# A change to a kernel

A Trainium2 kernel in raw Bass. Each change is traced through the code before it is run; then its result is given, and at the end why.

## The inputs

From the reference program:

~~~python
kernel_name = 'mk_cond_resid_d4_seqx_r8_5b4a4c'
~~~

The reference program's inputs, by name, type and shape:

~~~text
x: float32 [8, 128, 512]
itok_B_0_15: int32 [8]
itok_B_0_7: int32 [8]
itok_B_0_4: int32 [8]
itok_B_2_6: int32 [8]
L0_cond_weight: float32 [16, 512, 512]
L1_cond_W: float32 [512, 512]
L1_cond_Wr: float32 [8, 512]
L1_cond_A: float32 [8, 16, 512]
L1_cond_B: float32 [8, 512, 16]
L2_cond_weight: float32 [512, 512]
L2_cond_bias: float32 [512]
L2_cond_lora_A: float32 [5, 512, 32]
L2_cond_lora_B: float32 [512, 32]
L3_cond_W_gate: float32 [1376, 512]
L3_cond_W_up: float32 [1376, 512]
L3_cond_W_down: float32 [512, 1376]
L3_cond_A_gate: float32 [1, 16, 16, 512]
L3_cond_B_gate: float32 [1, 16, 1376, 16]
L3_cond_A_up: float32 [1, 16, 16, 512]
L3_cond_B_up: float32 [1, 16, 1376, 16]
L3_cond_A_down: float32 [1, 16, 16, 1376]
L3_cond_B_down: float32 [1, 16, 512, 16]
~~~

## The kernel

This version passes the check below. Parts that the changes do not touch are left out, as marked.

~~~python
from contextlib import ExitStack
import concourse.bass as bass
from concourse import mybir
F32 = mybir.dt.float32
F32R = mybir.dt.float32r
I32 = mybir.dt.int32
U32 = mybir.dt.uint32
ALU = mybir.AluOpType
ACT = mybir.ActivationFunctionType
P = 128
B, S, D = 8, 128, 512
C = D // P
T = B * S
H = 2
HB = B // H
HT = T // H
E, R = 8, 16
ER = E * R
TM1 = ER + E
R2 = 32
RG = 2 * R
FC = 11
LANG_BIAS = 5.0
SCALING1 = 2.0
SCALING = 0.5
BANK = 512
KC = C - 1
WARM_UP = 9
W0_RING = 3
ACT_RING = 8
PAIRS = FC // 2
STEPS = 2 * PAIRS + 1
A11, A12, A22, S1, S2, S3, S4 = range(7)
def bass_four_residual_layers(nc, xT, ids0, ids1, ids2, ids3, w0, w1, aw1, b1, w2, a2, b2, bias2,
                              wgu, agu, sel, bgu, wd, ad, bd, out):
    ctx = ExitStack()
    with ctx:
        base = (nc.sbuf_base + 31) // 32 * 32
        def at(name, off, shape, dt=F32):
            return nc.alloc_sbuf_tensor_at(name, [P, *shape], dt, offset=base + off)
        KB = 1024
# ... lines 42 to 83 left out
        tx = [at(f"tx{i}", o_act + (52 + 4 * i) * KB, [HB, 2, S]) for i in range(4)]
        s_tmp = at("s_tmp", o_ad + 6 * KB, [4, 2, P])
        part = [[at(f"part{g}_{k}", o_act + (72 + 8 * g + 2 * k) * KB, [HT]) for k in range(4)] for g in range(2)]
        act_f = at("act_f", o_act + 24 * KB, [FC, T])
        ad_raw = at("ad_raw", o_ad, [B, FC, R])
        td_st = at("td_st", o_act + 68 * KB, [T], F32R)
        td_sb = at("td_sb", o_wgu + 12 * KB, [H, S])
        td_sel = at("td_sel", o_ad + 10 * KB, [2, P])
# ... lines 92 to 99 left out
        def own(name, shape, dt=F32):
            n = 4
            for k in shape:
                n *= k
            t = at(name, m[0], shape, dt)
            m[0] += (n + 31) // 32 * 32
            return t
# ... lines 107 to 129 left out
        bank = [ctx.enter_context(nc.psum_tensor(f"bank{i}", [P, BANK], F32)) for i in range(8)]
        def sem(name):
            return ctx.enter_context(nc.semaphore(name))
# ... lines 133 to 138 left out
        agu_in, sel_in = sem("agu_in"), sem("sel_in")
        wgu_in = [sem(f"wgu_in{i}") for i in range(4)]
        bgu_in = sem("bgu_in")
        ad_in, bd_in = sem("ad_in"), sem("bd_in")
        wd_in = [sem(f"wd_in{o}") for o in range(C)]
        out_sent = sem("out_sent")
        const_step, ident_ready, masks_ready, iota_ready = (sem(n) for n in (
            "const_step", "ident_ready", "masks_ready", "iota_ready"))
        t3_zeroed, td_zeroed = sem("t3_zeroed"), sem("td_zeroed")
        td_sel_step, td_banks_zeroed = sem("td_sel_step"), sem("td_banks_zeroed")
        x0_hi, x0_lo = sem("x0_hi"), sem("x0_lo")
        w0_raw_used, l0_tm, l0_tr = sem("w0_raw_used"), sem("l0_tm"), sem("l0_tr")
        l1_tm, l1_tr = sem("l1_tm"), sem("l1_tr")
        l2_tm, l3_tm, t2_done, t3_done = sem("l2_tm"), sem("l3_tm"), sem("t2_done"), sem("t3_done")
        main_done = sem("main_done")
        p1_done, p5_done, p6_done, p7_done = sem("p1_done"), sem("p5_done"), sem("p6_done"), sem("p7_done")
# ... lines 155 to 157 left out
        xt_formed, xt_hi, xt_lo = sem("xt_formed"), sem("xt_hi"), sem("xt_lo")
        s_formed, wc_hi, wc_lo = sem("s_formed"), sem("wc_hi"), sem("wc_lo")
        wd_hi, wd_lo = sem("wd_hi"), sem("wd_lo")
        td_tm, td_done, down_done = sem("td_tm"), sem("td_done"), sem("down_done")
# ... lines 162 to 164 left out
        x_hi, t2_hi, t3_copied, t3_hi = sem("x_hi"), sem("t2_hi"), sem("t3_copied"), sem("t3_hi")
# ... lines 166 to 174 left out
        t2_lo, t3_lo = sem("t2_lo"), sem("t3_lo")
# ... lines 176 to 178 left out
        def w0_landed(b):
            return 16 * (b // W0_RING + (b % W0_RING > 0))
        def number(l, h, o):
            return 8 * (l - 1) + C * h + o
        def x_splits(l, h, o):
            return number(l, h, o) + 1 - (2 if (l, h) == (2, 1) else 0)
        def thin1_bank(h, j):
            return bank[4 + j if h == 0 else j]
        def by_batch(tokens):
            return tokens.rearrange("p (b s) -> p b s", s=S)
        def x_f_tokens(o, cols):
            return x_f[:, cols.start // S:cols.stop // S, o]
        splits = [f"w1_{o}" for o in range(C)] + ["b1", "a2"] + [f"w2_{o}" for o in range(C)] + ["b2"]
        nth = {name: i + 1 for i, name in enumerate(splits)}
        def split_views(name):
            if name == "b1":
                return b1_raw[:], b1_hl[:, 0], b1_hl[:, 1]
            if name == "a2":
                return a2_raw[:], a2_hl[:, :, :, 0], a2_hl[:, :, :, 1]
            if name == "b2":
                return b2_raw[:], b2_st[:], None
            raw, hl = (w1_raw, w1_hl) if name[1] == "1" else (w2_raw, w2_hl)
            o = int(name[3:])
            return raw[:, o], hl[:, 0, o], hl[:, 1, o]
# ... lines 203 to 207 left out
        def t3_block(h, g, par):
            rows = slice(64 * par, 64 * par + 64)
            dst = t3_st[rows, g, h * HT:(h + 1) * HT].rearrange("p (q b s) -> p q b s", b=2, s=S)
            src = t3_bank(h, g)[rows, 0:2 * S].rearrange("p (q s) -> p q s", s=S)
            return dst[:, :, par], src
        def t3_bank(h, g):
            return bank[((7, 6), (3, 7))[h][g]]
        def td_block(h, par):
            rows = slice(64 * par, 64 * par + 64)
            dst = td_st[rows, h * HT:(h + 1) * HT].rearrange("p (q b s) -> p q b s", b=2, s=S)
            src = bank[6 + h][rows, 0:2 * S].rearrange("p (q s) -> p q s", s=S)
            return dst[:, :, par], src
        DOWN_PIECES = [(o, slice(h * HT, (h + 1) * HT)) for h in range(H) for o in range(C)][:-1]
        DOWN_PIECES += [(C - 1, slice(first, first + 2 * S)) for first in (T - 4 * S, T - 2 * S)]
        def down_bank(o, cols):
            last = o == C - 1 and cols.start == T - 2 * S
            return bank[0 if last else (o if cols.start < HT else 4 + o)][:, cols.start % HT:(cols.stop - 1) % HT + 1]
        def rows_of(n):
            if n == STEPS - 1:
                return (0, 0), (0, 1)
            return (n // 2 * 2 + 1, n % 2), (n // 2 * 2 + 2, n % 2)
        F_ORDER = [*range(1, FC), 0]
        def raw_slot(fc):
            return F_ORDER.index(fc) % 4
        def raw_uses(fc):
            return F_ORDER.index(fc) // 4 + 1
        def wgu_block(n, i, first, end):
            fc, g = rows_of(n)[i]
            return wgu_raw[raw_slot(fc)][:, first:end, g]
        def bgu_views(n, i):
            raw = bgu_raw[:, 0, :, i] if n == STEPS - 1 else bgu_raw[:, i, :, n % 2]
            return raw, bgu_st[1 - i][:, :, n % 2]
        def bgu_count(n, i):
            return 2 * n + i + 1
        def parts(n, k):
            return 4 * (n // 2) + k + 1
        def c_place(k):
            return k // 2, k % 2
        def wc_views(n, part_of):
            w = wc[1 - n % 2]
            if part_of == 0:
                src, rows = wgu_block(n, 0, 0, C).rearrange("p (k c) m -> p k c m", k=2), slice(A11, A12 + 1)
            elif part_of == 1:
                src, rows = s_tmp[:], slice(S1, S4 + 1)
            else:
                src, rows = wgu_block(n, 1, 2, C).unsqueeze(1), slice(A22, A22 + 1)
            return src, w[:, 0, rows], w[:, 1, rows]
        def xt_views(k):
            return [v.rearrange("p c (b s) -> p b c s", s=S) for v in xt_place(k)]
        def xt_place(k):
            return [xb[:, i, 0:2, HT:T] if k == 0 else xt[k - 1][:, i] for i in range(2)]
        def act_piece(i):
            return F_ORDER[i % FC], slice(i // FC * HT, (i // FC + 1) * HT)
        PIECES = H * FC
        C_PART = (0, 2, 3, 1)
        block = ctx.enter_context(nc.Block())
        @block.sync
        def _(sp):
            def ids_of(src, last):
                _, ids = nc.values_load_multi_w_load_instructions(
                    src[0:1, 0:B], engines=[mybir.EngineType.SP], min_val=0, max_val=last,
                    skip_runtime_bounds_check_because="each id only forms the DRAM address of a transfer, "
                                                      "and the transfer checks that address itself")
                return ids
# ... lines 272 to 305 left out
            for b in range(B):
                sp.dma_start(agu_raw[:, b], agu[adapter3[b]]).then_inc(agu_in, 16)
            def load_wgu(fc):
                sp.dma_start(wgu_raw[raw_slot(fc)][:], wgu[fc]).then_inc(wgu_in[raw_slot(fc)], 16)
            def load_bgu(p):
                for b in range(B):
                    rows = slice(64 * (b % 2), 64 * (b % 2) + 64)
                    if p < PAIRS:
                        f1 = 2 * p + 1
                        sp.dma_start(bgu_raw[rows, :, b // 2],
                                     bgu[adapter3[b], f1:f1 + 2].rearrange("f r n -> r f n")).then_inc(bgu_in, 16)
                    else:
                        sp.dma_start(bgu_raw[rows, 0, b // 2], bgu[adapter3[b], 0]).then_inc(bgu_in, 16)
            sp.wait_ge(w12_lo, nth["w2_3"])
# ... lines 320 to 323 left out
            load_wgu(4)
            sp.wait_ge(l2_tm, 2)
            for b in range(B):
                sp.dma_start(ad_raw[:, b], ad[adapter3[b]]).then_inc(ad_in, 16)
            for p in range(1, PAIRS + 1):
                sp.wait_ge(bgu_ready, bgu_count(2 * p - 1, 1))
                load_bgu(p)
                if p < PAIRS:
                    sp.wait_ge(wc_lo, 3 * 2 * p)
                    for fc in F_ORDER[2 * p + 2:2 * p + 4]:
                        load_wgu(fc)
            sp.wait_ge(bgu_ready, bgu_count(STEPS - 1, 1))
            sp.wait_ge(wc_lo, 3 * STEPS)
            for o in range(C):
                sp.dma_start(wd_raw[:, o], wd[o]).then_inc(wd_in[o], 16)
            sp.wait_ge(c22_ready, STEPS)
            for b in range(B):
                rows = slice(64 * (b % 2), 64 * (b % 2) + 64)
                sp.dma_start(bd_raw[rows, b // 2], bd[adapter3[b]]).then_inc(bd_in, 16)
            for i, (o, cols) in enumerate(DOWN_PIECES):
                sp.wait_ge(x3_sum, i + 1)
                sp.dma_start(out[o, :, cols].rearrange("p (b s) -> p b s", s=S), x_f_tokens(o, cols)).then_inc(out_sent, 16)
            sp.wait_ge(out_sent, 16 * len(DOWN_PIECES))
        @block.gpsimd
        def _(pool):
            pool.memset(ident[:], 0.0).then_inc(const_step, 1)
            pool.wait_ge(const_step, 1)
            pool.affine_select(out=ident[:], in_=ident[:], compare_op=ALU.not_equal, fill=1.0, base=0,
                               pattern=[[-1, P]], channel_multiplier=1).then_inc(ident_ready, 1)
            pool.iota(iota_e[:], [[1, E]], base=0, channel_multiplier=0,
                      allow_small_or_imprecise_dtypes=True).then_inc(iota_ready, 1)
            pool.wait_ge(l0_tr, B)
            pool.wait_ge(w12_lo, nth["a2"])
            pool.wait_ge(main_done, 8)
            pool.memset(t3_sel[:], 0.0).then_inc(t3_sel_step, 1)
            pool.wait_ge(t3_sel_step, 1)
            pool.wait_ge(sel_in, 16)
            for g in range(2):
                for j in range(HB):
                    rows = slice(32 * j, 32 * j + 32)
                    first = 64 * (j % 2)
                    pool.tensor_copy(t3_sel[rows, g, j // 2, first:first + 64],
                                     sel_raw[rows, g * P:g * P + 64]).then_inc(t3_sel_step, 1)
                pool.wait_ge(t3_sel_step, 1 + HB * (g + 1))
            pool.memset(td_sel[:], 0.0).then_inc(td_sel_step, 1)
            pool.wait_ge(td_sel_step, 1)
            for j in range(HB):
                rows = slice(32 * j, 32 * j + 32)
                first = 64 * (j % 2)
                pool.tensor_copy(td_sel[rows, j // 2, first:first + 64],
                                 sel_raw[rows, 3 * P:3 * P + 64]).then_inc(td_sel_step, 1)
            pool.wait_ge(td_sel_step, 1 + HB)
            pool.wait_ge(sel_copied, 1)
            pool.wait_ge(hi_lo_copied, 1)
            pool.memset(t3_st[:].bitcast(F32), 0.0).then_inc(t3_zeroed, 1)
            def form_s(n):
                for fc, _ in rows_of(n):
                    pool.wait_ge(wgu_in[raw_slot(fc)], 16 * raw_uses(fc))
                if n == 0:
                    pool.wait_ge(l2_tm, H)
                else:
                    pool.wait_ge(wc_lo, 3 * n - 1)
                (a11, a12), (a21, a22) = ((wgu_block(n, i, 0, 2), wgu_block(n, i, 2, C)) for i in range(2))
                pool.tensor_tensor(s_tmp[:, 0], a21, a22, ALU.add).then_inc(s_formed, 1)
                pool.tensor_tensor(s_tmp[:, 2], a11, a21, ALU.subtract).then_inc(s_formed, 1)
                pool.wait_ge(s_formed, 4 * n + 1)
                pool.tensor_tensor(s_tmp[:, 1], s_tmp[:, 0], a11, ALU.subtract).then_inc(s_formed, 1)
                pool.wait_ge(s_formed, 4 * n + 3)
                pool.tensor_tensor(s_tmp[:, 3], a12, s_tmp[:, 1], ALU.subtract).then_inc(s_formed, 1)
            for n in range(STEPS):
                form_s(n)
                if n == 2:
                    pool.wait_ge(t3_done, H)
                    pool.memset(td_st[:].bitcast(F32), 0.0).then_inc(td_zeroed, 1)
        @block.scalar
        def _(act):
            def high(dst, src):
                return act.activation(dst, src, ACT.Copy)
            def split_hi(name):
                s, n = split_source[name]
                act.wait_ge(s, n)
                raw, hi, _ = split_views(name)
                high(hi, raw).then_inc(w12_hi, 1)
            def copy_y0(b):
                act.wait_ge(l0_tm, b + 1)
                if b >= 2:
                    act.wait_ge(l0_tr, b - 1)
                act.activation(y0[b % 2][:], bank[b % 2][:], ACT.Copy).then_inc(y0_copied, 1)
            def x1_high(b):
                cols = slice(b * S, (b + 1) * S)
                act.wait_ge(x1_sum, b + 1)
                high(xb[:, 0, :, cols], x_f[:, b]).then_inc(x1_hi, 1)
            def x0_high(b):
                act.wait_ge(x_in[b], 16)
                high(xa[:, 0, 1:C, b * S:(b + 1) * S], x_f[:, b, 1:C]).then_inc(x0_hi, 1)
            for b in range(2):
                act.dma_start(x_f[:, b], xT[b]).then_inc(x_in[b], 16)
            for b in range(1, B):
                x0_high(b)
                if b > W0_RING:
                    act.wait_ge(l0_tm, b - W0_RING + 1)
                for k in range(KC):
                    if k == KC - 1:
                        copy_y0(b - 1)
                    act.wait_ge(w0_in[b % W0_RING][k], w0_landed(b))
                    high(w0_hl[b % W0_RING][:, 0, k], w0_raw[b % W0_RING][:, 1 + k]).then_inc(w0_hi, 1)
                if b == 7:
                    split_hi("w1_0")
                    split_hi("w1_1")
                if b >= 2:
                    x1_high(b - 2)
            split_hi("w1_2")
            copy_y0(7)
            x1_high(6)
            split_hi("w1_3")
            split_hi("b1")
            def router_exp(h):
                act.wait_ge(gap_ready, h + 1)
                act.activation(gap_e[:], gap[:], ACT.Exp).then_inc(gap_exp, 1)
            def hg_high(h):
                act.wait_ge(l1_tr, h + 1)
                high(hg_hl[:, 0, h * HT:(h + 1) * HT], bank[0][:]).then_inc(hg_hi, 1)
            def x_high(l, h, o):
                n = number(l, h, o)
                cols = slice(h * HT, (h + 1) * HT)
                dst = (xa if l == 1 else xb)[:, 0, o, cols]
                act.wait_ge(x_sum, n + 1)
                high(by_batch(dst), x_f_tokens(o, cols)).then_inc(x_hi, 1)
# ... lines 452 to 463 left out
            def t2_uv_high(h):
                act.wait_ge(l2_tm, h + 1)
                high(uv[0:2 * R2, h * HT:(h + 1) * HT], bank[h][0:2 * R2]).then_inc(t2_uv_hi, 1)
            def t2_high(h):
                act.wait_ge(t2_done, h + 1)
                high(t2_st[:, h * HT:(h + 1) * HT], bank[2 + h][:]).then_inc(t2_hi, 1)
            def wc_high(n, part_of):
                src, hi, _ = wc_views(n, part_of)
                if part_of == 0:
                    if n >= 2:
                        act.wait_ge(c21_ready, n - 1)
                    for fc, _ in rows_of(n):
                        act.wait_ge(wgu_in[raw_slot(fc)], 16 * raw_uses(fc))
                elif part_of == 1:
                    act.wait_ge(s_formed, 4 * (n + 1))
                high(hi, src).then_inc(wc_hi, 1)
            def bgu_high(n, i):
                raw, st = bgu_views(n, i)
                act.wait_ge(bgu_in, 16 * B * (n // 2 + 1))
                if n >= 2:
                    act.wait_ge(c22_ready, n - 1)
                elif i == 1:
                    act.wait_ge(main_done, 16)
                high(st, raw).then_inc(bgu_hi, 1)
            def xt_high(k):
                act.wait_ge(xt_formed, k + 1)
                if k > 0:
                    act.wait_ge(main_done, 16)
                high(xt_views(k)[0], tx[k][:]).then_inc(xt_hi, 1)
# ... lines 493 to 508 left out
            def t3_copy(h):
                act.wait_ge(l3_tm, h + 1)
                high(t3_sb[:, h], bank[3][:, h * S:(h + 1) * S]).then_inc(t3_copied, 1)
            def t3_high(h):
                act.wait_ge(t3_done, h + 1)
                act.wait_ge(t3_zeroed, 1)
                for g, par in T3_BLOCKS:
                    dst, src = t3_block(h, g, par)
                    high(dst, src).then_inc(t3_hi, 1)
            def copy_part(n, k):
                done, b = ((p1_done, 0), (p5_done, 2), (p6_done, 0), (p7_done, 0))[k]
                act.wait_ge(done, n + 1)
                if n >= 2:
                    act.wait_ge(silu_done if n % 2 == 0 else act_mul, 4 * (n // 2))
                high(part[n % 2][k][:], bank[4 * (n % 2) + b][:]).then_inc(part_copied[n % 2], 1)
            def silu(p, k):
                i, h = c_place(k)
                fc = rows_of(2 * p)[i][0]
                act.wait_ge(c_added, 8 * p + k + 1)
                act.activation(act_f[:, fc, h * HT:(h + 1) * HT], part[0][C_PART[k]][:], ACT.Silu).then_inc(silu_done, 1)
            def act_high(i):
                f, cols = act_piece(i)
                if i >= ACT_RING:
                    act.wait_ge(act_used, i - ACT_RING + 1)
                high(act_hl[i % ACT_RING][:, 0], act_f[:, f, cols]).then_inc(act_hi, 1)
            def wd_high(f):
                if f == 0:
                    for o in range(C):
                        act.wait_ge(wd_in[o], 16)
                high(wd_hl[:, F_ORDER[f], 0], wd_raw[:, :, F_ORDER[f]]).then_inc(wd_hi, 1)
            def td_copy(h):
                act.wait_ge(td_tm, h + 1)
                high(td_sb[:, h], bank[4 + h][:, 0:S]).then_inc(td_copied, 1)
            def td_high(h):
                act.wait_ge(td_done, h + 1)
                act.wait_ge(td_zeroed, 1)
                for par in range(2):
                    dst, src = td_block(h, par)
                    high(dst, src).then_inc(td_hi, 1)
# ... lines 548 to 574 left out
            for i in range(2):
                bgu_high(2, i)
            for n in range(2, STEPS):
                p, g = divmod(n, 2)
                more = n + 1 < STEPS
                if g == 1:
                    for k in (2, 3):
                        silu(p, k)
                if more:
                    wc_high(n + 1, 0)
                copy_part(n, 0)
                copy_part(n, 1)
                if more:
                    wc_high(n + 1, 1)
                copy_part(n, 2)
                if more:
                    wc_high(n + 1, 2)
                if not more:
                    silu(p, 0)
                elif g == 0:
                    for k in (0, 1):
                        silu(p, k)
                copy_part(n, 3)
                if more:
                    for i in range(2):
                        bgu_high(n + 1, i)
            silu(PAIRS, 1)
            act.wait_ge(c22_ready, STEPS)
            for i in range(5):
                wd_high(i)
# ... lines 605 to 620 left out
        def _(dve):
            def low(dst, src, hi):
                return dve.tensor_tensor(dst, src, hi.bitcast(F32), ALU.subtract)
            def split_lo(name):
                raw, hi, lo = split_views(name)
                dve.wait_ge(w12_hi, nth[name])
                if name == "b2":
                    low(hi[64:P], raw[64:P], hi[64:P]).then_inc(w12_lo, 1)
                else:
                    low(lo, raw, hi).then_inc(w12_lo, 1)
            def x1_add(b):
                dve.wait_ge(l0_tr, b + 1)
                dve.tensor_tensor(x_f[:, b], bank[2 + b % 2][:].rearrange("p (c t) -> p c t", c=C),
                                  x_f[:, b], ALU.add).then_inc(x1_sum, 1)
            def x1_low(b):
                cols = slice(b * S, (b + 1) * S)
                dve.wait_ge(x1_hi, b + 1)
                low(xb[:, 1, :, cols], x_f[:, b], xb[:, 0, :, cols]).then_inc(x1_lo, 1)
            def sum_ranks1(h, j):
                dve.wait_ge(l1_tm, HB * h + j + 1)
                dve.tensor_copy(h_sum[h][:, j], thin1_bank(h, j)[:, 0:TM1]).then_inc(ranks_summed, 1)
            steps = [0]
            def step(ins):
                steps[0] += 1
                ins.then_inc(router_step, 1)
                dve.wait_ge(router_step, steps[0])
            def bias_of_language():
                dve.wait_ge(lang_in, 16)
                dve.wait_ge(iota_ready, 1)
                step(dve.tensor_copy(lang_f[:], lang_i[:]))
                step(dve.tensor_tensor(lang_bias[:], iota_e[:].unsqueeze(1).to_broadcast([P, B, E]),
                                       lang_f[:].unsqueeze(2).to_broadcast([P, B, E]), ALU.is_equal))
                step(dve.tensor_scalar(lang_bias[:], lang_bias[:], LANG_BIAS, None, ALU.mult))
# ... lines 654 to 656 left out
            def x0_low(b):
                cols = slice(b * S, (b + 1) * S)
                dve.wait_ge(x0_hi, b)
                low(xa[:, 1, 1:C, cols], x_f[:, b, 1:C], xa[:, 0, 1:C, cols]).then_inc(x0_lo, 1)
# ... lines 661 to 678 left out
            def router(h):
# ... lines 680 to 683 left out
                dve.wait_ge(ranks_summed, HB * h + HB)
                step(dve.tensor_tensor(logits[:], h_sum[h][:, :, ER:TM1], lang_bias[:, HB * h:HB * h + HB], ALU.add))
                for j in range(HB):
                    ins = dve.max(top_v[:, j], logits[:, j])
                step(ins)
                if h == 1:
                    dve.wait_ge(gap_exp, 1)
                dve.tensor_tensor(gap[:], top_v[:, :, 1], top_v[:, :, 0], ALU.subtract).then_inc(gap_ready, 1)
                for j in range(HB):
                    ins = dve.max_index(top_i[:, j], top_v[:, j], logits[:, j])
# ... lines 694 to 698 left out
                dve.wait_ge(gap_exp, h + 1)
                step(dve.tensor_scalar(gate_w[:, 0], gap_e[:], 1.0, None, ALU.add))
                step(dve.reciprocal(gate_w[:, 1], gate_w[:, 0]))
                step(dve.tensor_scalar(gate_w[:, 2], gate_w[:, 1], SCALING1, None, ALU.mult))
# ... lines 703 to 706 left out
                step(ins)
                step(dve.tensor_tensor(logits[:], eq[:, 0], eq[:, 1], ALU.add))
                dve.tensor_tensor(h_gated[h][:].rearrange("p j (e r) -> p j e r", e=E),
                                  h_sum[h][:, :, 0:ER].rearrange("p j (e r) -> p j e r", e=E),
                                  logits[:].unsqueeze(3).to_broadcast([P, HB, E, R]),
                                  ALU.mult).then_inc(h_gated_ready, 1)
            def hg_low(h):
                cols = slice(h * HT, (h + 1) * HT)
                dve.wait_ge(hg_hi, h + 1)
                low(hg_hl[:, 1, cols], bank[0][:], hg_hl[:, 0, cols]).then_inc(hg_lo, 1)
            def x_add(l, h, o):
                n = number(l, h, o)
                dst = x_f_tokens(o, slice(h * HT, (h + 1) * HT))
                dve.wait_ge(main_done, n + 1)
                if l == 1:
                    ins = dve.tensor_tensor(dst, by_batch(bank[4 + n % 4][:]), dst, ALU.add)
                else:
                    ins = dve.scalar_tensor_tensor(out=dst, in0=by_batch(bank[4 + n % 4][:]), scalar=bias_sb[:, o:o + 1],
                                                   in1=dst, op0=ALU.add, op1=ALU.add)
                ins.then_inc(x_sum, 1)
            def x_low(l, h, o):
                cols = slice(h * HT, (h + 1) * HT)
                xs = xa if l == 1 else xb
                dve.wait_ge(x_hi, x_splits(l, h, o))
                low(by_batch(xs[:, 1, o, cols]), x_f_tokens(o, cols), by_batch(xs[:, 0, o, cols])).then_inc(x_lo, 1)
            router(0)
            split_lo("w1_3")
            x1_add(7)
            x1_low(6)
            x1_low(7)
            split_lo("b1")
            hg_low(0)
            split_lo("a2")
            def residual(l, h, between):
                for o in range(C + 1):
                    if o < C:
                        x_add(l, h, o)
                    if o > 0:
                        x_low(l, h, o - 1)
                        if between:
                            split_lo(between.pop(0))
            residual(1, 0, ["w2_0", "w2_1", "w2_2"])
            router(1)
            split_lo("w2_3")
            hg_low(1)
            split_lo("b2")
            residual(1, 1, [])
            dve.wait_ge(bias_in, 16)
            def t2_uv_low(h):
                cols = slice(h * HT, (h + 1) * HT)
                dve.wait_ge(t2_uv_hi, h + 1)
                low(uv[2 * R2:4 * R2, cols], bank[h][0:2 * R2], uv[0:2 * R2, cols]).then_inc(t2_uv_lo, 1)
            def t2_low(h):
                cols = slice(h * HT, (h + 1) * HT)
                dve.wait_ge(masks_ready, 1)
                dve.wait_ge(t2_hi, h + 1)
                dve.scalar_tensor_tensor(out=t2_st[:, cols], in0=t2_st[:, cols].bitcast(F32),
                                         scalar=lo_rows16[:, 0:1], in1=bank[2 + h][:], op0=ALU.mult,
                                         op1=ALU.add).then_inc(t2_lo, 1)
            def low_rows(st, raw):
                return dve.scalar_tensor_tensor(out=st, in0=st.bitcast(F32), scalar=lo_rows16[:, 0:1], in1=raw,
                                                op0=ALU.mult, op1=ALU.add)
            def wc_low(n, part_of):
                src, hi, lo = wc_views(n, part_of)
                dve.wait_ge(wc_hi, 3 * n + part_of + 1)
                low(lo, src, hi).then_inc(wc_lo, 1)
            def bgu_low(n, i):
                raw, st = bgu_views(n, i)
                dve.wait_ge(bgu_hi, bgu_count(n, i))
                low_rows(st, raw).then_inc(bgu_ready, 1)
            def form_t(k):
                b11, b12, b21, b22 = (x_f[:, h * HB:(h + 1) * HB, 2 * d:2 * d + 2] for d in range(2) for h in range(H))
                if k == 0:
                    dve.wait_ge(x_sum, number(2, 1, 1) + 1)
                    ins = dve.tensor_tensor(tx[0][:], b12, b11, ALU.subtract)
                elif k == 1:
                    dve.wait_ge(x_sum, number(2, 1, 3) + 1)
                    dve.wait_ge(xt_formed, 1)
                    ins = dve.tensor_tensor(tx[1][:], b22, tx[0][:], ALU.subtract)
                elif k == 2:
                    ins = dve.tensor_tensor(tx[2][:], b22, b12, ALU.subtract)
                else:
                    dve.wait_ge(xt_formed, 2)
                    ins = dve.tensor_tensor(tx[3][:], b21, tx[1][:], ALU.subtract)
                ins.then_inc(xt_formed, 1)
            def xt_low(k):
                hi, lo = xt_views(k)
                dve.wait_ge(xt_hi, k + 1)
                low(lo, tx[k][:], hi).then_inc(xt_lo, 1)
            t2_uv_low(0)
            dve.wait_ge(sel_in, 16)
            dve.tensor_copy(hi_lo[:], sel_raw[:, 4 * P:4 * P + 1]).then_inc(hi_lo_copied, 1)
            t2_low(0)
            residual(2, 0, [])
            t2_uv_low(1)
            wc_low(0, 0)
            t2_low(1)
            for part_of in (1, 2):
                wc_low(0, part_of)
            wc_low(1, 0)
            bgu_low(0, 0)
            x_add(2, 1, 0)
            x_add(2, 1, 1)
            form_t(0)
            x_add(2, 1, 2)
            xt_low(0)
            x_low(2, 1, 2)
            x_add(2, 1, 3)
            form_t(1)
            x_low(2, 1, 3)
            def t3_low(h):
                if h == 0:
                    dve.wait_ge(hi_lo_copied, 1)
                for i, (g, par) in enumerate(T3_BLOCKS):
                    dst, src = t3_block(h, g, par)
                    dve.wait_ge(t3_hi, 4 * h + i + 1)
                    dve.scalar_tensor_tensor(out=dst, in0=dst.bitcast(F32),
                                             scalar=hi_lo[64 * par:64 * par + 64, 0:1],
                                             in1=src, op0=ALU.mult, op1=ALU.add).then_inc(t3_lo, 1)
            def add_c(n, k):
                ready, b = ((c11_ready, 1), (c12_ready, 2), (c21_ready, 3), (c22_ready, 0))[k]
                dve.wait_ge(ready, n + 1)
                dve.wait_ge(part_copied[n % 2], parts(n, C_PART[k]))
                dst = part[n % 2][C_PART[k]]
                dve.tensor_tensor(dst[:], bank[4 * (n % 2) + b][:], dst[:], ALU.add).then_inc(c_added, 1)
            def act_product(p, k):
                i, h = c_place(k)
                dst = act_f[:, rows_of(2 * p)[i][0], h * HT:(h + 1) * HT]
                dve.wait_ge(silu_done, 4 * p + k + 1)
                dve.wait_ge(c_added, 8 * p + 4 + k + 1)
                dve.tensor_tensor(dst, part[1][C_PART[k]][:], dst, ALU.mult).then_inc(act_mul, 1)
            def odd_product(h):
                dst = act_f[:, 0, h * HT:(h + 1) * HT]
                dve.wait_ge(silu_done, 4 * PAIRS + h + 1)
                dve.wait_ge(c_added, 8 * PAIRS + 2 + h + 1)
                dve.tensor_tensor(dst, part[0][C_PART[2 + h]][:], dst, ALU.mult).then_inc(act_mul, 1)
            def act_low(i):
                f, cols = act_piece(i)
                dve.wait_ge(act_hi, i + 1)
                low(act_hl[i % ACT_RING][:, 1], act_f[:, f, cols], act_hl[i % ACT_RING][:, 0]).then_inc(act_lo, 1)
            def wd_low(f):
                dve.wait_ge(wd_hi, f + 1)
                fc = F_ORDER[f]
                low(wd_hl[:, fc, 1], wd_raw[:, :, fc], wd_hl[:, fc, 0]).then_inc(wd_lo, 1)
            def zero_td_bank(h):
                dve.wait_ge(c_added, 8 * PAIRS)
                dve.memset(bank[4 + h][:, 0:S], 0.0).then_inc(td_banks_zeroed, 1)
            def td_low(h):
                dve.wait_ge(td_hi, 2 * h + 2)
                for par in range(2):
                    dst, src = td_block(h, par)
                    dve.scalar_tensor_tensor(out=dst, in0=dst.bitcast(F32), scalar=hi_lo[64 * par:64 * par + 64, 0:1],
                                             in1=src, op0=ALU.mult, op1=ALU.add).then_inc(td_lo, 1)
            def x3_add(i):
                o, cols = DOWN_PIECES[i]
                dst = x_f_tokens(o, cols)
                dve.wait_ge(down_done, i + 1)
                dve.tensor_tensor(dst, by_batch(down_bank(o, cols)), dst, ALU.add).then_inc(x3_sum, 1)
            xt_low(1)
            form_t(2)
            form_t(3)
            t3_low(0)
            bgu_low(0, 1)
            for part_of in (1, 2):
                wc_low(1, part_of)
            xt_low(2)
            xt_low(3)
            t3_low(1)
            add_c(0, 0)
            for i in range(2):
                bgu_low(1, i)
            for k in range(1, 4):
                add_c(0, k)
            wc_low(2, 0)
            add_c(1, 0)
            act_product(0, 0)
            for part_of in (1, 2):
                wc_low(2, part_of)
            add_c(1, 1)
            act_product(0, 1)
            for i in range(2):
                bgu_low(2, i)
            for n in range(2, STEPS):
                p, g = divmod(n, 2)
                more = n + 1 < STEPS
                for k in (2, 3):
                    add_c(n - 1, k)
                if more:
                    wc_low(n + 1, 0)
                else:
                    for h in range(H):
                        zero_td_bank(h)
                if g == 0:
                    for k in (2, 3):
                        act_product(p - 1, k)
                add_c(n, 0)
                if g == 1:
                    act_product(p, 0)
                if more:
                    for part_of in (1, 2):
                        wc_low(n + 1, part_of)
                add_c(n, 1)
                if g == 1:
                    act_product(p, 1)
                if more:
                    for i in range(2):
                        bgu_low(n + 1, i)
            for h in range(H):
                add_c(STEPS - 1, 2 + h)
                odd_product(h)
            for i in range(5):
                wd_low(i)
                act_low(i)
            for i in range(5, FC):
                wd_low(i)
                act_low(i)
                if i == 8:
                    for h in range(H):
                        td_low(h)
            dve.wait_ge(bd_hi, 1)
            low_rows(bd_st[:], bd_raw[:]).then_inc(bd_ready, 1)
            for i in range(FC, PIECES - C):
                act_low(i)
            for k in range(C):
                x3_add(k)
                act_low(PIECES - C + k)
            for k in range(C, len(DOWN_PIECES)):
                x3_add(k)
        @block.tensor
        def _(pe):
            def transposes(dst, srcs):
                for k, src in enumerate(srcs):
                    ins = pe.transpose(dst[:, k * P:(k + 1) * P], src, ident[:])
                return ins
            def transpose_y0(b):
                pe.wait_ge(y0_copied, b + 1)
                if b >= 2:
                    pe.wait_ge(x1_sum, b - 1)
                transposes(bank[2 + b % 2], [y0[b % 2][:, c * P:(c + 1) * P] for c in range(C)]).then_inc(l0_tr, 1)
            def thin1(h, j):
                b = HB * h + j
                pe.wait_ge(x1_sum, b + 1)
                if h == 1:
                    pe.wait_ge(x1_sum, B)
                    pe.wait_ge(hg_lo, 1)
                for c in range(C):
                    ins = pe.matmul(thin1_bank(h, j)[:, 0:TM1], x_f[:, b, c], aw1_raw[:, c],
                                    start=(c == 0), stop=(c == C - 1))
                ins.then_inc(l1_tm, 1)
# ... lines 956 to 958 left out
            for b in range(B):
# ... lines 960 to 964 left out
                if b == 0:
                    for c in range(C):
                        pe.wait_ge(w0c_in[c], 16)
                        ins = pe.matmul(bank[0][:], x_f[:, b, c], raw[:, c], start=(c == 0), stop=(c == C - 1))
                else:
                    pe.wait_ge(w0_in[b % W0_RING][0], w0_landed(b))
                    pe.matmul(bank[b % 2][:], x_f[:, b, 0], raw[:, 0], start=True,
# ... lines 972 to 987 left out
            def split_product(dst, w_hi, w_lo, x, h, start, stop, cols=None):
                if cols is None:
                    cols = slice(h * HT, (h + 1) * HT)
                pe.matmul(dst, w_hi, x[0][:, cols], start=start, stop=False)
                pe.matmul(dst, w_hi, x[1][:, cols], start=False, stop=False)
                return pe.matmul(dst, w_lo, x[0][:, cols], start=False, stop=stop)
            def base(l, h, o):
                n = number(l, h, o)
                x, hl = (xb, w1_hl) if l == 1 else (xa, w2_hl)
                if n < 4:
                    pe.wait_ge(ranks_summed, n + 1)
                else:
                    pe.wait_ge(x_sum, n - 3)
                pe.wait_ge(w12_lo, nth[f"w{l}_{o}"])
                for c in range(C):
                    split_product(bank[4 + n % 4][:], hl[:, 0, o, c], hl[:, 1, o, c], (x[:, 0, c], x[:, 1, c]), h,
                                  c == 0, False)
            def lora1(h, o):
                n = number(1, h, o)
                cols = slice(o * P, (o + 1) * P)
                split_product(bank[4 + n % 4][:], b1_hl[:, 0, cols], b1_hl[:, 1, cols],
                              (hg_hl[:, 0], hg_hl[:, 1]), h, False, True).then_inc(main_done, 1)
# ... lines 1010 to 1024 left out
            def thin(h, a_hl, x):
                for j in range(HB):
                    b = HB * h + j
                    for c in range(C):
                        for k in range(2):
                            ins = pe.matmul(bank[h][0:64, j * S:(j + 1) * S],
                                            a_hl[:, b, c].rearrange("p k r -> p (k r)"),
                                            x[:, k, c, b * S:(b + 1) * S],
                                            start=(c == 0 and k == 0), stop=(c == C - 1 and k == 1))
                return ins
            def delta2(h, o):
                pe.matmul(bank[4 + number(2, h, o) % 4][:], b2_st[:, o * P:(o + 1) * P],
                          t2_st[:, h * HT:(h + 1) * HT], start=False, stop=True).then_inc(main_done, 1)
            pe.wait_ge(w12_lo, nth["a2"])
            for h in range(H):
                pe.wait_ge(x_lo, x_splits(1, h, C - 1))
                thin(h, a2_hl, xa).then_inc(l2_tm, 1)
                base(2, h, 0)
                pe.wait_ge(sel_copied, 1)
# ... lines 1044 to 1054 left out
            def thin3(h):
                pe.wait_ge(x_sum, number(2, h, C - 1) + 1)
                for c in range(C):
                    for j in range(HB):
                        b = HB * h + j
                        ins = pe.matmul(bank[3][32 * j:32 * j + RG, h * S:(h + 1) * S], agu_raw[:, b, c], x_f[:, b, c],
                                        start=(c == 0), stop=(c == C - 1))
                ins.then_inc(l3_tm, 1)
            def sum_ranks(h):
                pe.wait_ge(t3_copied, h + 1)
                if h == 1:
                    pe.wait_ge(t3_lo, 4)
                for g in range(2):
                    for q in range(2):
                        ins = pe.matmul(t3_bank(h, g)[:, q * S:(q + 1) * S], t3_sel[:, g, q], t3_sb[:, h], start=True,
                                        stop=True)
                ins.then_inc(t3_done, 1)
            def lora3(dst, n, i, h):
                g = rows_of(n)[i][1]
                for q in range(2):
                    pair = 2 * h + q
                    ins = pe.matmul(dst[:, q * 2 * S:(q + 1) * 2 * S], bgu_views(n, i)[1][:, pair],
                                    t3_st[:, g, pair * 2 * S:(pair + 1) * 2 * S], start=False, stop=(q == 1),
                                    skip_group_check=True)
                return ins
            def x_block(d, h):
                cols = slice(h * HT, (h + 1) * HT)
                return [[xb[:, i, 2 * d + c, cols] for c in range(2)] for i in range(2)]
            def t_block(k):
                return [[v[:, c] for c in range(2)] for v in xt_place(k)]
            def product(dst, n, a, x, start, stop):
                w = wc[1 - n % 2]
                for c in range(2):
                    hi, lo = w[:, 0, a, c], w[:, 1, a, c]
                    pe.matmul(dst[:], hi, x[0][c], start=(start and c == 0), stop=False, skip_group_check=True)
                    pe.matmul(dst[:], hi, x[1][c], start=False, stop=False, skip_group_check=True)
                    ins = pe.matmul(dst[:], lo, x[0][c], start=False, stop=(stop and c == 1), skip_group_check=True)
                return ins
            def banks_of(n):
                return (bank[4 * (n % 2) + k] for k in range(4))
            def p1(n):
                x, _, _, _ = banks_of(n)
                pe.wait_ge(wc_lo, 3 * n + 1)
                if n == 0:
                    pe.wait_ge(x_lo, x_splits(2, 0, C - 1))
                if n == 1:
                    pe.wait_ge(x_sum, number(2, 1, C - 1) + 1)
                if n >= 2:
                    pe.wait_ge(c_added, 4 * (n - 1))
                product(x, n, A11, x_block(0, 0), True, True).then_inc(p1_done, 1)
            def p2(n):
                _, w, _, _ = banks_of(n)
                product(w, n, A12, x_block(1, 0), True, False)
            def lora_w(n):
                _, w, _, _ = banks_of(n)
                if n == 0:
                    pe.wait_ge(t3_lo, 4)
                pe.wait_ge(bgu_ready, bgu_count(n, 0))
                lora3(w, n, 0, 0).then_inc(c11_ready, 1)
            def p5(n):
                _, _, y, _ = banks_of(n)
                pe.wait_ge(wc_lo, 3 * n + 2)
                if n == 0:
                    pe.wait_ge(xt_lo, 1)
                product(y, n, S1, t_block(0), True, True).then_inc(p5_done, 1)
            def p6(n):
                x, _, _, _ = banks_of(n)
                pe.wait_ge(part_copied[n % 2], parts(n, 0))
                if n == 0:
                    pe.wait_ge(xt_lo, 2)
                product(x, n, S2, t_block(1), False, True).then_inc(p6_done, 1)
            def p3(n):
                _, _, y, _ = banks_of(n)
                pe.wait_ge(part_copied[n % 2], parts(n, 1))
                if n == 0:
                    pe.wait_ge(x_lo, x_splits(2, 1, C - 1))
                product(y, n, S4, x_block(1, 1), False, False)
            def lora_y(n):
                _, _, y, _ = banks_of(n)
                if n == 0:
                    pe.wait_ge(t3_lo, 8)
                lora3(y, n, 0, 1).then_inc(c12_ready, 1)
            def p7(n):
                x, _, _, _ = banks_of(n)
                pe.wait_ge(part_copied[n % 2], parts(n, 2))
                if n == 0:
                    pe.wait_ge(xt_lo, 3)
                product(x, n, S3, t_block(2), False, True).then_inc(p7_done, 1)
            def p4(n):
                _, _, _, z = banks_of(n)
                pe.wait_ge(wc_lo, 3 * n + 3)
                if n == 0:
                    pe.wait_ge(xt_lo, 4)
                product(z, n, A22, t_block(3), True, False)
            def lora_z_x(n):
                x, _, _, z = banks_of(n)
                pe.wait_ge(bgu_ready, bgu_count(n, 1))
                lora3(z, n, 1, 0).then_inc(c21_ready, 1)
                pe.wait_ge(part_copied[n % 2], parts(n, 3))
                lora3(x, n, 1, 1).then_inc(c22_ready, 1)
            pe.wait_ge(agu_in, 16 * B)
            thin3(0)
            p1(0)
            p2(0)
            pe.wait_ge(t3_sel_step, 1 + 2 * HB)
            pe.wait_ge(x_sum, number(2, 1, C - 1) + 1)
            sum_ranks(0)
            p5(0)
            thin3(1)
            p1(1)
            p2(1)
            p6(0)
            sum_ranks(1)
            lora_w(0)
            p3(0)
            p5(1)
            p7(0)
            p6(1)
            lora_y(0)
            p4(0)
            lora_z_x(0)
            p3(1)
            p7(1)
            lora_w(1)
            lora_y(1)
            p4(1)
            lora_z_x(1)
            for n in range(2, STEPS):
                p1(n)
                p2(n)
                lora_w(n)
                p5(n)
                p6(n)
                p3(n)
                lora_y(n)
                p7(n)
                p4(n)
                lora_z_x(n)
            def down_ranks(i):
                fc = F_ORDER[i]
                for h in range(H):
                    pe.wait_ge(act_mul, 2 * i + h + 1 if i == FC - 1 else 2 * (FC - 1))
                    for j in range(HB):
                        b = HB * h + j
                        ins = pe.matmul(bank[4 + h][32 * j:32 * j + R, 0:S], ad_raw[:, b, fc],
                                        act_f[:, fc, b * S:(b + 1) * S], start=(i == 0), stop=(i == FC - 1))
                    if i == FC - 1:
                        ins.then_inc(td_tm, 1)
            def down_main(i, first, end):
                f, tokens = act_piece(i)
                hl = act_hl[i % ACT_RING]
                for o, cols in DOWN_PIECES[first:end]:
                    here = slice(cols.start - tokens.start, cols.stop - tokens.start)
                    ins = split_product(down_bank(o, cols), wd_hl[:, f, 0, o], wd_hl[:, f, 1, o],
                                        (hl[:, 0], hl[:, 1]), None, i % FC == 0, False, here)
                return ins
            def down_lora(i):
                o, cols = DOWN_PIECES[i]
                for first in range(cols.start, cols.stop, 2 * S):
                    pair_cols = slice(first, first + 2 * S)
                    dst = down_bank(o, cols)[:, first - cols.start:first - cols.start + 2 * S]
                    ins = pe.matmul(dst, bd_st[:, first // (2 * S), o * P:(o + 1) * P],
                                    td_st[:, pair_cols], start=False, stop=(pair_cols.stop == cols.stop))
                ins.then_inc(down_done, 1)
            def spread_ranks(h):
                pe.wait_ge(td_copied, h + 1)
                for q in range(2):
                    ins = pe.matmul(bank[6 + h][:, q * S:(q + 1) * S], td_sel[:, q], td_sb[:, h], start=True,
                                    stop=True)
                ins.then_inc(td_done, 1)
            pe.wait_ge(ad_in, 16 * B)
            pe.wait_ge(td_banks_zeroed, H)
            for i in range(FC):
                down_ranks(i)
            for i in range(PIECES):
# ... lines 1230 to 1233 left out
                if i == FC:
                    pe.wait_ge(td_lo, 4)
                    pe.wait_ge(x3_sum, 1)
                first, end = (0, C) if h == 0 else (C, len(DOWN_PIECES))
                if f < FC - 1:
                    down_main(i, first, end).then_inc(act_used, 1)
                else:
                    for k in range(first, end):
                        ins = down_main(i, k, k + 1)
# ... lines 1243 to 1252 left out
def kernel(**inputs):
# ... lines 1254 to 1258 left out
    def chunked(w):
        *lead, k, n = w.shape
        return np.moveaxis(w.reshape(*lead, k // P, P, n), -3, -2)
    def padded(w, axis):
        shape = list(w.shape)
        shape[axis] = FC * P
        z = np.zeros(shape, w.dtype)
        z[tuple(slice(0, n) for n in w.shape)] = w
        return z
    def stacked(w, copies):
        *lead, r, n = w.shape
        return np.broadcast_to(w[..., None, :, :], (*lead, copies, r, n)).reshape(*lead, copies * r, n)
    def rank_sums():
        row, col = np.arange(P)[:, None], np.arange(P)[None]
        gate_up = [(row // R % 2 == g) & (row % R == col % R) for g in range(2)]
        same = np.concatenate([*gate_up, row % R2 == col % R2, row % R == col % R], axis=1)
        return np.concatenate([same * SCALING, -(row // R % 2)], axis=1).astype(np.float32)
# ... lines 1276 to 1302 left out
    for name, v in arrays.items():
        v = np.ascontiguousarray(v)
        feed[f"in_{name}"] = v
        args.append(nc.dram_tensor(f"in_{name}", v.shape, mb.dt.from_np(v.dtype), kind="ExternalInput").ap())
    out = nc.dram_tensor("out_0", (C, P, T), mb.dt.float32, kind="ExternalOutput").ap()
# ... lines 1308 to 1311 left out
~~~

## The check

Each version is built for the chip and then run in the instruction-level simulator with its race detector on. The run must end, and the outputs must be finite and agree with the reference within bounds. A version can fail by a data race, a semaphore race, a deadlock, NaN or inf, wrong values, a read of memory that it has not written, or a refusal by the build. The simulator fills memory that was never written with NaN and refuses most reads of bytes that still belong to an earlier tile.

## Change 1, to the kernel above

~~~diff
--- before.py
+++ after.py
@@ -376,25 +376,8 @@
             pool.wait_ge(sel_copied, 1)
             pool.wait_ge(hi_lo_copied, 1)
             pool.memset(t3_st[:].bitcast(F32), 0.0).then_inc(t3_zeroed, 1)
-            def form_s(n):
-                for fc, _ in rows_of(n):
-                    pool.wait_ge(wgu_in[raw_slot(fc)], 16 * raw_uses(fc))
-                if n == 0:
-                    pool.wait_ge(l2_tm, H)
-                else:
-                    pool.wait_ge(wc_lo, 3 * n - 1)
-                (a11, a12), (a21, a22) = ((wgu_block(n, i, 0, 2), wgu_block(n, i, 2, C)) for i in range(2))
-                pool.tensor_tensor(s_tmp[:, 0], a21, a22, ALU.add).then_inc(s_formed, 1)
-                pool.tensor_tensor(s_tmp[:, 2], a11, a21, ALU.subtract).then_inc(s_formed, 1)
-                pool.wait_ge(s_formed, 4 * n + 1)
-                pool.tensor_tensor(s_tmp[:, 1], s_tmp[:, 0], a11, ALU.subtract).then_inc(s_formed, 1)
-                pool.wait_ge(s_formed, 4 * n + 3)
-                pool.tensor_tensor(s_tmp[:, 3], a12, s_tmp[:, 1], ALU.subtract).then_inc(s_formed, 1)
-            for n in range(STEPS):
-                form_s(n)
-                if n == 2:
-                    pool.wait_ge(t3_done, H)
-                    pool.memset(td_st[:].bitcast(F32), 0.0).then_inc(td_zeroed, 1)
+            pool.wait_ge(t3_done, H)
+            pool.memset(td_st[:].bitcast(F32), 0.0).then_inc(td_zeroed, 1)
         @block.scalar
         def _(act):
             def high(dst, src):
@@ -766,6 +749,25 @@
             def low_rows(st, raw):
                 return dve.scalar_tensor_tensor(out=st, in0=st.bitcast(F32), scalar=lo_rows16[:, 0:1], in1=raw,
                                                 op0=ALU.mult, op1=ALU.add)
+            def form_s(n, k):
+                (a11, a12), (a21, a22) = ((wgu_block(n, i, 0, 2), wgu_block(n, i, 2, C)) for i in range(2))
+                if k == 0:
+                    for fc, _ in rows_of(n):
+                        dve.wait_ge(wgu_in[raw_slot(fc)], 16 * raw_uses(fc))
+                    if n == 0:
+                        dve.wait_ge(l2_tm, H)
+                    else:
+                        dve.wait_ge(wc_lo, 3 * n - 1)
+                    ins = dve.tensor_tensor(s_tmp[:, 0], a21, a22, ALU.add)
+                elif k == 1:
+                    dve.wait_ge(s_formed, 4 * n + 1)
+                    ins = dve.tensor_tensor(s_tmp[:, 1], s_tmp[:, 0], a11, ALU.subtract)
+                elif k == 2:
+                    ins = dve.tensor_tensor(s_tmp[:, 2], a11, a21, ALU.subtract)
+                else:
+                    dve.wait_ge(s_formed, 4 * n + 3)
+                    ins = dve.tensor_tensor(s_tmp[:, 3], a12, s_tmp[:, 1], ALU.subtract)
+                ins.then_inc(s_formed, 1)
             def wc_low(n, part_of):
                 src, hi, lo = wc_views(n, part_of)
                 dve.wait_ge(wc_hi, 3 * n + part_of + 1)
@@ -799,12 +801,16 @@
             t2_low(0)
             residual(2, 0, [])
             t2_uv_low(1)
+            for k in (0, 2, 1, 3):
+                form_s(0, k)
             wc_low(0, 0)
             t2_low(1)
             for part_of in (1, 2):
                 wc_low(0, part_of)
             wc_low(1, 0)
             bgu_low(0, 0)
+            for k in (0, 2, 1, 3):
+                form_s(1, k)
             x_add(2, 1, 0)
             x_add(2, 1, 1)
             form_t(0)
@@ -871,12 +877,13 @@
                 wc_low(1, part_of)
             xt_low(2)
             xt_low(3)
-            t3_low(1)
-            add_c(0, 0)
             for i in range(2):
                 bgu_low(1, i)
-            for k in range(1, 4):
+            t3_low(1)
+            for k in range(4):
                 add_c(0, k)
+            for k in (0, 2, 1, 3):
+                form_s(2, k)
             wc_low(2, 0)
             add_c(1, 0)
             act_product(0, 0)
@@ -889,10 +896,15 @@
             for n in range(2, STEPS):
                 p, g = divmod(n, 2)
                 more = n + 1 < STEPS
+                if more:
+                    form_s(n + 1, 0)
+                    form_s(n + 1, 2)
                 for k in (2, 3):
                     add_c(n - 1, k)
                 if more:
+                    form_s(n + 1, 1)
                     wc_low(n + 1, 0)
+                    form_s(n + 1, 3)
                 else:
                     for h in range(H):
                         zero_td_bank(h)
@@ -1170,8 +1182,8 @@
             p5(1)
             p7(0)
             p6(1)
+            p4(0)
             lora_y(0)
-            p4(0)
             lora_z_x(0)
             p3(1)
             p7(1)
~~~

### Trace

1. The hunks in order.
 - Pool loses `form_s` and its loop. It keeps `pool.wait_ge(t3_done, H)` and the `td_st` memset.
 - DVE gains `form_s(n, k)`, touching `s_tmp`, `wgu_raw`, `wgu_in`, `l2_tm`, `wc_lo` and `s_formed`.
 - Steps 0 and 1 are formed after `t2_uv_low(1)` and after `bgu_low(0, 0)`.
 - `bgu_low(1, i)` moves ahead of `t3_low(1)` and `add_c(0, 0)`, and step 2 is formed before `wc_low(2, 0)`.
 - In the loop, step n+1 is formed as k = 0, 2, then 1, then 3, around `add_c(n - 1, ...)` and `wc_low(n + 1, 0)`.
 - On PE, `p4(0)` moves ahead of `lora_y(0)`. This touches bank 3 (z) and bank 2 (y), with `wc_lo`, `xt_lo` and `t3_lo`.

2. Counts of `s_formed`. The order is 0, 2, 1, 3 everywhere. For n=0, k=0 brings 1, k=2 brings 2, k=1 waits for 1 and brings 3, k=3 waits for 3 and brings 4. For n=3 the values are 13, 14, 15, 16 with waits at 13 and 15. For n=10 they are 41 to 44 with waits at 41 and 43. The Trainium skill states that a DVE same-engine read after write needs a semaphore. `dve.wait_ge(s_formed, 4 * n + 1)` covers `s_tmp[:, 0]` and `4 * n + 3` covers `s_tmp[:, 1]`, since VectorE is a strict FIFO. `wc_high(n, 1)` waits for 4(n+1), so it sees all four rows. Closed.

3. Can new sums overwrite `s_tmp` while old ones are read? `form_s(1, 0)` waits `wc_lo` >= 2, which is `wc_low(0, 1)`, itself after `wc_hi` 2. `form_s(2, 0)` waits for 5, which is `wc_low(1, 1)`. `form_s(3, 0)` waits for 8, issued just before the loop. `form_s(10, 0)` waits for 29, issued in trip n=8. Both readers of the previous step have ended. First use: `l2_tm` >= 2 is kept, and `ad_raw` (5632 bytes) ends below `o_ad + 6 * KB`. Closed by `dve.wait_ge(wc_lo, 3 * n - 1)`.

4. Does a `wgu` load now wait on a DVE stuck in `form_s`? Step 4 needs fc 5 and 6, loaded after `bgu_ready` 4 and `wc_lo` 6. Both come before the loop, and `form_s(4, 0)` is in trip n=3. Step 6 needs `bgu_ready` 8 and `wc_lo` 12, reached in trip 2, and is formed in trip 5. Step 10 needs fc 0 after `bgu_ready` 16 and `wc_lo` 24, reached in trip 6, and is formed in trip 9. Steps 0 to 2 need only blocks that a nearby `wc_low` also needs through `wc_high`. No cycle here.

5. Steady ACT/DVE cycle, trip n=2. `form_s(3, 1)` stands behind `add_c(1, 3)`, which needs `c22_ready` 2 and the fourth copy of step 1. ACT issues that copy before it reaches `wc_high(3, 1)`. `form_s(3, 3)` stands behind `wc_low(3, 0)`, whose `wc_high(3, 0)` precedes `wc_high(3, 1)`. No circle. In the prologue the ACT order is in left-out lines (548 to 574), so `bgu_low(1, i)` before `t3_low(1)` cannot be fully checked.

6. Pool memset of `td_st`, `o_act` 68 to 72 KiB. The tx buffers end at 68 and `part` starts at 72, so the printed neighbours do not overlap it. It still waits `t3_done` 2. It formerly also came after `wc_lo` 5; an earlier owner in the left-out layout cannot be named.

7. Operands of the moved sums: fp32 SBUF tensors over all 128 partitions, so both inputs start in quadrant 0. Legal on VectorE.

8. The PE move. Which tile does `p4(0)` overwrite? `banks_of(0)` gives z = `bank[3]`, and `product(z, n, A22, t_block(3), True, False)` writes all 512 columns, starting afresh. Who used bank 3 last? `t3_bank(h, g)` is `bank[((7, 6), (3, 7))[h][g]]`, so h=1, g=0 is bank 3. `sum_ranks(1)` writes its columns 0 to 255. Then ACT `t3_high(1)` and DVE `t3_low(1)` read them through `t3_block(1, 0, par)`; `t3_low` takes `in1=src` straight from PSUM.

9. What ordered those reads before `p4(0)`? In the old order, `lora_y(0)` came first with `pe.wait_ge(t3_lo, 8)`, the count of all eight `t3_low` blocks. That wait guarded the t3_st rows and also bank 3. In the new order `p4(0)` comes ahead of it and waits only `wc_lo` 3 and `xt_lo` 4.

10. Do those waits imply `t3_low(1)`? The DVE order is `xt_low(2)`, `xt_low(3)`, `bgu_low(1, 0)`, `bgu_low(1, 1)`, `t3_low(1)`. `xt_lo` 4 is `xt_low(3)`, which lies before all of `t3_low(1)`. The two `bgu_low` calls now stand between them and widen the gap.

11. Could an earlier PE wait cover it? From `sum_ranks(1)` to `p4(0)` the waits are: `t3_lo` 4 and `bgu_ready` 1 in `lora_w(0)`; `part_copied[0]` 2 and `x_lo` in `p3(0)`; `wc_lo` 5 in `p5(1)`; `part_copied[0]` 3 and `xt_lo` 3 in `p7(0)`; `part_copied[1]` 1 in `p6(1)`. The direct DVE counts stop before `t3_low(1)`; `wc_lo` 5 is `wc_low(1, 1)`.

12. The ACT route: `copy_part(1, 0)` itself waits only `p1_done` 2. It could imply `t3_low(1)` only if ACT first waited on a later DVE result. `wc_high(2, 0)` cannot precede it, because that needs `c21_ready` 1 from `lora_z_x(0)`, which is behind `p6(1)`. `silu(0, 1)` needs `c12_ready` 1 through `c_added` 2, also behind `p6(1)`. Only `silu(0, 0)` could, since `add_c(0, 0)` is after `t3_low(1)`; its place is left out. No printed line makes this edge.

13. Consequence: `t3_low(1)` on DVE may read bank 3 while PE writes it. The Trainium skill says a TensorE write and a VectorE read in one bank and quadrant collide, with wrong data. All four quadrants are shared here. If the write lands first, `t3_st` also takes gate/up partial sums in place of rank values.

14. Ranking. The `s_tmp` move closes on `wc_lo` and `s_formed`. The hidden ACT prologue leaves a smaller chance of a hang. The fault that printed lines show is `p4(0)` writing bank 3 with no wait on `t3_lo` 8, against the reads of `t3_low(1)`. An ordering-based detector should report this before values are compared. The forecast is a data race on PSUM bank 3.

Verdict before the run: it fails with a data race (chance of passing: 9 in 100).

### Result

The version failed with a data race.

~~~text
PsumBankConflict: PSUM bank conflict (core 0): PE WRITE(bank3) and the earlier DVE READ(bank3) both use PSUM bank 3, partitions 0-31, and nothing orders them: the earlier instruction is DVE instruction #180 and engine PE is only synchronized with DVE instructions through #177.
Prior Instruction I-1760 : DVE TensorScalarPtr wait:S[t3_hi]>=5 out=[dt.float32r@t3_st_80_set+512:[[2048, 64], [256, 2], [1, 128]]] in=[dt.float32@t3_st_80_set+512:[[2048, 64], [256, 2], [1, 128]], dt.float32@hi_lo_124_set:[[1, 64], [1, 1]], dt.float32@bank3_set:[[512, 64], [1, 256]]] op0=AluOpType.mult reverse0=False op1=AluOpType.add reverse1=False apply_transpose=False is_tensor_scalar_addr=False is_scalar_tensor_tensor=True is_tensor_tensor_scan=False negate_second_output=False  update:S[t3_lo]++1
Current Instruction I-2941 :  PE Matmult wait:S[xt_lo]>=4 out=[dt.float32@bank3_set:[[512, 128], [1, 512]]] in=[dt.float32r@xt2_90_set:[[2048, 128], [1, 512]], dt.float32r@wc_gate_132_set+512:[[3584, 128], [1, 128]]] start_tensor_calc=True stop_tensor_calc=False tile_size=(128, 128) tile_position=(0, 0) 
~~~

## Trying a fix

Steps 8 to 11 found this. DVE #180, waiting `t3_hi` >= 5, is the first block of `t3_low(1)`; #177 is `xt_low(3)`, matching PE's `xt_lo` >= 4, with two `bgu_low` between. The moved `p4(0)` needs `t3_lo` 8 itself before writing bank 3.

~~~diff
--- before.py
+++ after.py
@@ -1158,4 +1158,5 @@
                 if n == 0:
                     pe.wait_ge(xt_lo, 4)
+                    pe.wait_ge(t3_lo, 8)
                 product(z, n, A22, t_block(3), True, False)
             def lora_z_x(n):
~~~

Count 8 follows all four DVE reads of `t3_low(1)`, and each of those follows its ACT read through `t3_hi`, so bank 3 is free. `lora_y(0)`, next on PE, already had this wait, and nothing that `t3_low(1)` needs stands after `p4(0)`, so no new circle arises. Bank 7 stays covered by the same count. The remaining risk is a hang or overlap resting on the left-out ACT prologue and layout, reached only after this point. Chance of passing: 88 in 100.

The patched version passed the check.

The run confirms that `t3_lo` 8 closes the conflict and that the moved DVE work passes with it; the patched version was not run on a chip. This cures the fault. `p4(0)` keeps its new place but can no longer start ahead of the wait it was moved past, and `lora_y(0)` now repeats a wait already met. The forecast's "reached only after this point" holds for what the first run had not reached, but not for the whole left-out ACT prologue: `p6(1)`, ahead of `p4(0)`, already waits for a copy that it issues.

## Why change 1 failed

A PE write must be ordered after another engine's earlier reads of the same PSUM bank and quadrant, whether it starts the bank afresh or adds to it. In the first kernel `lora_y(0)` ran first, and its `pe.wait_ge(t3_lo, 8)` also protected bank 3.

A chip is exposed too. By the Trainium skill's PSUM page, a TensorE write and a VectorE read in one bank and quadrant at once raise `PSUM_COLLISION` and can return wrong data. Not run on a chip.

The trace in hindsight. The trace's forecast was right, and by the real cause. Steps 8 to 11 decided it and hold. The `s_formed`, `wc_lo`, `bgu_ready` and `part_copied` counts recount as written, and `ad_raw` is 5632 bytes. In step 5 the fourth copy reaches `add_c(1, 3)` through `c22_ready` 2 and through `add_c(1, 2)` ahead of it, which waits for `part_copied[1]` 4, while its own `part_copied[1]` wait is for 2; the conclusion there is unchanged.

Steps 5 and 12 rested partly on the left-out ACT prologue. The message settles step 12: PE is synchronized with DVE only through #177, so no hidden `silu(0, 0)` edge helped. The hang left open in steps 5 and 14 does not occur in the patched version, which keeps the same DVE order. Step 6's doubt over the earlier owner of `td_st` raised no report in the simulator there; the layout itself stays unprinted.

To carry over. When a PE product is moved ahead of another, look up which earlier tensors used its PSUM bank, and whether the wait guarding their last readers sits in the instruction group it was moved past, even if that wait seems to guard an SBUF operand.
